# A change to a kernel

A Trainium2 kernel in raw Bass. Each change is traced through the code before it is run; then its result is given, and at the end why.

## The inputs

From the reference program:

~~~python
kernel_name = 'mk_flamingo_gated_d1_seqx_r4_d19e44'
~~~

The reference program's inputs, by name, type and shape:

~~~text
x: float32 [4, 512, 256]
ctx_768: float32 [4, 1024, 192]
g_xattn: float32 [1]
g_ffn: float32 [1]
L0_xattn_Wq: float32 [256, 256]
L0_xattn_bq: float32 [256]
L0_xattn_Wk: float32 [192, 256]
L0_xattn_bk: float32 [256]
L0_xattn_Wv: float32 [192, 256]
L0_xattn_bv: float32 [256]
L0_xattn_Wo: float32 [256, 256]
L0_xattn_bo: float32 [256]
L0_ffn_norm_weight: float32 [256]
L0_ffn_router_w: float32 [8, 256]
L0_ffn_sw1: float32 [256, 1024]
L0_ffn_sb1: float32 [1024]
L0_ffn_sw2: float32 [1024, 256]
L0_ffn_sb2: float32 [256]
L0_ffn_ew1: float32 [8, 256, 1024]
L0_ffn_eb1: float32 [8, 1024]
L0_ffn_ew2: float32 [8, 1024, 256]
L0_ffn_eb2: float32 [8, 256]
~~~

## The kernel

This version passes the check below. Parts that the changes do not touch are left out, as marked.

~~~python
from contextlib import ExitStack
import concourse.bass as bass
from concourse import mybir
ALU = mybir.AluOpType
ACT = mybir.ActivationFunctionType
AX = mybir.AxisListType
F32 = mybir.dt.float32
F32R = mybir.dt.float32r
BF16 = mybir.dt.bfloat16
I32 = mybir.dt.int32
U32 = mybir.dt.uint32
P = 128
LN_EPS, RMS_EPS, TOP_EPS = 1e-5, 1e-8, 1e-6
Z_LOW, Z_HIGH = -88.7, 16.635533
CLAMP = 10000.0
LOGIT_SAFE, V_SAFE = 40.0, 1e24
COMBINE_E = [13, 13, 14, 14, 15, 15]
AHEAD = 6
def flamingo_block(nc, x, ctx_kv, g_xattn, g_ffn, wq, bq, wk, bk, wv, bv, wo, bo,
                   norm_w, router_w, sw1, sb1, sw2, sb2, ew1, eb1, ew2, eb2, out):
    B, NQ, D = x.shape
    _, NK, CK = ctx_kv.shape
    E, _, H = ew1.shape
    HEADS, DH = 16, 16
    PH = P // DH
    SCALE = float(DH) ** -0.5
    QT = NQ // P
    T = B * QT
    KT = NK // P
    KD = D // P
    CH = CK // 2
    HM = H // P
    GROUPS = HEADS // 4
    CHUNK = 2 * P
    SHARED = B * NQ // CHUNK
    SLOTS = (2 * B * NQ - E) // CHUNK + E
    CAP = B * NQ + CHUNK
    S, R = "shared", "routed"
    CHUNKS = [(S, c) for c in range(AHEAD)] + [(R, j) for j in range(SLOTS)] + [(S, c) for c in range(AHEAD, SHARED)]
    SETS = SLOTS + 2
    def set_of(i):
        kind, c = CHUNKS[i]
        return c + 1 if kind == R else 0 if c < AHEAD else SETS - 1
    def last_of(s):
        return max(i for i in range(len(CHUNKS)) if set_of(i) == s)
    PASSES = ((0, 0), (0, 1), (1, 0))
    ROWS = 64 + len(PASSES) * DH
    DEEP = 4
    x_t = x.rearrange("b (t p) d -> b p t d", p=P)
    ctx_t = ctx_kv.rearrange("b (t p) c -> b p t c", p=P)
    out_t = out.rearrange("b (t p) d -> (b t) p d", p=P)
    k_rows = nc.dram_tensor("k_rows", (B, 2, D, NK), F32).ap()
    q_rows = nc.dram_tensor("q_rows", (B, 2, D, NQ), F32).ap()
    slot_x = nc.dram_tensor("slot_x", (E * CAP, D + 1), F32).ap()
    y_tok = nc.dram_tensor("y_tok", (2 * B * NQ + CHUNK, D), F32).ap()
    maxima = nc.dram_tensor("maxima", (B, HEADS // 2, P, 2 * NQ), F32).ap()
    b1_cols = nc.dram_tensor("b1_cols", (E + 1, P, HM), F32).ap()
    with ExitStack() as top:
        def sem(name):
            return top.enter_context(nc.semaphore(name))
        def sb(name, shape, dt=F32, scope=top):
            return scope.enter_context(nc.sbuf_tensor(name, shape, dt))
        x_sb = sb("x_sb", [P, T, D])
        normed = sb("normed", [P, T, D + 1])
        wo_p = [sb(f"wo_p{i}", [P, KD, D], F32R) for i in range(2)]
        ident = sb("ident", [P, P])
        before = sb("before", [P, P])
        ones = sb("ones", [P, P])
        bo_bc = sb("bo_bc", [P, D])
        tanh_g = sb("tanh_g", [P, 2])
        g_bc = sb("g_bc", [P, 2])
        rw_t = sb("rw_t", [P, KD, E])
        iota_e = sb("iota_e", [P, E])
        iota_s = sb("iota_s", [P, SLOTS])
        stat6 = sb("stat6", [P, QT, 6])
        mv = sb("mv", [P, 2, QT, 2])
        rs = sb("rs", [P, 4, QT])
        ra = sb("ra", [P, QT])
        rt = sb("rt", [P, QT])
        ms = sb("ms", [P, QT])
        half_neg = sb("half_neg", [P, QT])
        z_all = sb("z_all", [P, T, 2])
        e_all = sb("e_all", [P, 2, T])
        r_all = sb("r_all", [P, 2, T])
        dest = sb("dest", [P, 2, T], U32)
        flag = sb("flag", [1, 1], I32)
        one = ExitStack()
        k_stack = sb("k_stack", [P, HEADS // 2, NK], F32R, one)
        q_stack = sb("q_stack", [P, HEADS // 2, 2, NQ], F32R, one)
        v_sb = [sb(f"v{n}", [P, KT, HEADS, DH + 1], F32, one) for n in range(B)]
        qkv = ExitStack()
        ctx_raw = sb("ctx_raw", [P, KT, CK], F32, qkv)
        ctx_p = [sb(f"ctx_p{i}", [CH, 2, NK], F32R, qkv) for i in range(2)]
        xn_p = [sb(f"xn_p{i}", [P, KD, NQ], F32R, qkv) for i in range(2)]
        wq_p = [sb(f"wq_p{i}", [P, KD, D], F32R, qkv) for i in range(2)]
        wk_p = [sb(f"wk_p{i}", [CH, 2, D], F32R, qkv) for i in range(2)]
        wv_p = [sb(f"wv_p{i}", [CH, 2, D], F32R, qkv) for i in range(2)]
        bv_bc = sb("bv_bc", [P, 2, D], F32, qkv)
        qk_col = sb("qk_col", [P, 2 * KD], F32, qkv)
        bq_col, bk_col = qk_col[:, 0:KD], qk_col[:, KD:2 * KD]
        head_of = sb("head_of", [P, HEADS + PH], F32R, qkv)
        junk = sb("junk", [P, 512], BF16, qkv)
        v_ss = sb("v_ss", [P, B, KT // 2], F32, qkv)
        norm2 = sb("norm2", [HEADS, B, 3], I32, qkv)
        k_max = sb("k_max", [HEADS, B], F32, qkv)
        qk_max = sb("qk_max", [HEADS, B], F32, qkv)
        checks = sb("checks", [P, 2], F32, qkv)
        v_ok = sb("v_ok", [P, B, KT // 2], F32, qkv)
        raw = ExitStack()
        w_raw = sb("w_raw", [P, 4, 512], F32, raw)
        bias_rows = sb("bias_rows", [P, P], F32, raw)
        b1_all = sb("b1_all", [P, E + 1, HM], F32, raw)
        rw_rows = sb("rw_rows", [E, D], F32, raw)
        head_f = sb("head_f", [P, HEADS + PH], F32, raw)
        raw.close()
        stage_s = [sb(f"stage_s{i}", [P, 512], F32R, qkv) for i in range(DEEP)]
        stage_p = [[sb(f"stage_p{i}{j}", [P, 512], F32R, qkv) for j in range(2)] for i in range(DEEP)]
        qkv.close()
        prob = [[sb(f"prob{k}{i}", [P, 2, NQ], F32, one) for i in range(2)] for k in range(2)]
        clip = [sb(f"clip{i}", [P, 2, NQ], F32, one) for i in range(2)]
        high = [sb(f"high{i}", [P, 2, NQ], F32, one) for i in range(2)]
        is_num = sb("is_num", [P, 2, NQ], F32, one)
        keep = sb("keep", [P, 2], F32, one)
        after_at = ExitStack()
        o_t = sb("o_t", [P, GROUPS, NQ], F32, after_at)
        on = [sb(f"on{i}", [P, HEADS, DH], F32, after_at) for i in range(2)]
        on_p = [[sb(f"on_p{i}{j}", [P, KD, P], F32R, after_at) for j in range(2)] for i in range(2)]
        r_sum = sb("r_sum", [P, HEADS], F32, after_at)
        n_t = sb("n_t", [P, QT, KD, P], F32, after_at)
        nw_bc = sb("nw_bc", [P, D], F32, after_at)
        second = sb("second", [P, QT, D + 1], F32, after_at)
        logits = sb("logits", [P, QT, E], F32, after_at)
        z_c = sb("z_c", [P, QT, E], F32, after_at)
        z_top = sb("z_top", [P, QT, 8], F32, after_at)
        e_top = sb("e_top", [P, QT, 8], U32, after_at)
        mask = [sb(f"mask{i}", [P, QT, E], F32, after_at) for i in range(2)]
        mask_s = sb("mask_s", [P, QT, E], F32, after_at)
        upto = sb("upto", [P, QT + 1, E], F32, after_at)
        pos = sb("pos", [P, QT, E], F32, after_at)
        pick = sb("pick", [P, QT, E], F32, after_at)
        dest_f = sb("dest_f", [P, 2, QT], F32, after_at)
        n_i = sb("n_i", [P, E], I32, after_at)
        n_s = sb("n_s", [P, E], I32, after_at)
        n_slots = sb("n_slots", [P, E], F32, after_at)
        scan = sb("scan", [P, E], F32, after_at)
        scan_2 = sb("scan_2", [P, E], F32, after_at)
        reached = sb("reached", [P, SLOTS, E - 1], F32, after_at)
        pad_f = sb("pad_f", [P, E], F32, after_at)
        last_slot = sb("last_slot", [P, 1], F32, after_at)
        slot_n = sb("slot_n", [P, SLOTS], F32, after_at)
        slot_ef = sb("slot_ef", [P, SLOTS], F32, after_at)
        slot_1st = sb("slot_1st", [P, SLOTS], F32, after_at)
        after_at.close()
        one.close()
        two = ExitStack()
        raw_0 = [sb(f"w{i}_raw0", [P, 2048], F32, two) for i in (1, 2)]
        h_p0 = [sb(f"h_p0{j}", [P, HM, CHUNK], F32R, two) for j in range(2)]
        w1_p0 = [sb(f"w1_p0{j}", [P, KD, H], F32R, two) for j in range(2)]
        h_p1 = [sb(f"h_p1{j}", [P, HM, CHUNK], F32R, two) for j in range(2)]
        w2_p0 = [sb(f"w2_p0{j}", [P, HM, D], F32R, two) for j in range(2)]
        xt_p = [[sb(f"xt_p{i}{j}", [P, KD, CHUNK], F32R, two) for j in range(2)] for i in range(2)]
        h_f = [sb(f"h_f{i}", [P, 2, CHUNK], F32, two) for i in range(2)]
        y_sb = [sb(f"y_sb{i}", [P, 2, D], F32, two) for i in range(2)]
        h_p = [h_p0, h_p1]
        set_0 = dict(raw=raw_0, w1=w1_p0, w2=w2_p0)
        b1_sb = [sb(f"b1_sb{i}", [P, HM], F32, two) for i in range(3)]
        b2_sb = [sb(f"b2_sb{i}", [P, D], F32, two) for i in range(3)]
        zero_rows = sb("zero_rows", [P, 2, D + 1], F32, two)
        y_row = [sb(f"y_row{i}", [P, 2], U32, two) for i in range(4)]
        first = sb("first", [P, E + 1], F32, two)
        first_row = sb("first_row", [P, E], F32, two)
        pad_row = sb("pad_row", [P, E], I32, two)
        slot_e = sb("slot_e", [P, SLOTS], I32, two)
        slot_row = sb("slot_row", [P, SLOTS], I32, two)
        s_top = sb("s_top", [P, T, 2], F32, two)
        s_sum = sb("s_sum", [P, T], F32, two)
        w_top = sb("w_top", [P, T, 2], F32, two)
        x_in = [sb(f"x_in{i}", [P, 2, D + 1], F32, two) for i in range(2)]
        last_1 = ExitStack()
        y_all = [sb(f"y_all{i}", [P, T, D], F32, last_1) for i in range(2)]
        last_1.close()
        set_1 = dict(raw=[sb(f"w{i}_raw1", [P, 2048], F32, two) for i in (1, 2)],
                     w1=[sb(f"w1_p1{j}", [P, KD, H], F32R, two) for j in range(2)],
                     w2=[sb(f"w2_p1{j}", [P, HM, D], F32R, two) for j in range(2)])
        w1_raw = [w["raw"][0][:, :].rearrange("p (k h) -> p k h", k=KD) for w in (set_0, set_1)]
        w2_raw = [w["raw"][1][:, :].rearrange("p (k d) -> p k d", k=HM) for w in (set_0, set_1)]
        w1_p, w2_p = [[w[name] for w in (set_0, set_1)] for name in ("w1", "w2")]
        two.close()
        sc = [top.enter_context(nc.psum_tensor(f"sc{i}", [P, 2, 512], F32)) for i in range(3)]
        pv = top.enter_context(nc.psum_tensor("pv", [P, 512], F32))
        mb = top.enter_context(nc.psum_tensor("mb", [P, 512], F32))
# ... lines 192 to 225 left out
        slow_keep = sem("slow_keep")
        slow_logits = sem("slow_logits")
        stage_out = [sem(f"stage_out{i}") for i in range(DEEP)]
        stack_in = [sem(f"stack_in{h}") for h in range(2)]
        scores_done = sem("scores_done")
        exp_done = sem("exp_done")
        pv_done = sem("pv_done")
# ... lines 233 to 258 left out
        TX, TC, Q, K, V, N = range(6)
        PREP = []
# ... lines 261 to 272 left out
        FILLS = len(PREP)
        STAGED = [(n, kind, j) for n, kind, j in PREP if kind in (Q, K)]
        STAGES = len(STAGED)
        BY_ACT = (TX, TC, Q, K, V)
        def acts(f):
            return sum(kind in BY_ACT for _, kind, _ in PREP[:f + 1])
        def at(n, kind, j):
            return PREP.index((n, kind, j))
        def outs(i, s):
            return 32 * ((s - i + DEEP - 1) // DEEP)
        def stores(i, before_chunk):
            return sum(kind == R for k, (kind, _) in enumerate(CHUNKS) if k % 2 == i and k < before_chunk)
        def prep_bank(f):
            f %= 8
            return sc[f // 2][:, f % 2, :] if f < 6 else pv[:, :] if f == 6 else mb[:, :]
        def norm_staged(n, which):
            return [STAGED.index((n, Q, m) if which == 2 else (n, K, 2 * which + m)) for m in range(KD)]
        def norm_of(s):
            n, kind, j = STAGED[s]
            return at(n, N, 2 if kind == Q else j // 2)
        T1, T2, T3, T4, T5, T6 = range(6)
        POST = ((T1, 0), (T1, 1), (T2, 0), (T1, 2), (T2, 1), (T3, 0), (T1, 3), (T2, 2),
                (T3, 1), (T2, 3), (T3, 2), (T3, 3), (T4, 0), (T4, 1), (T5, 0), (T5, 1), (T6, 0))
        EARLY = 12
        WS = GROUPS * KT
        POST_AT = list(range(EARLY)) + [18, 19, 20, 21, 26]
        NORM_AT = 16
        X, EIGHTHS = "x", 8
        LAST_AT = list(range(EARLY)) + [17, 18, 19, 20, 23]
        LAST_NORM, SLOTS_AT = 14, 30
        COMBINE_AT = [EIGHTHS * (AHEAD + SLOTS) + k for k in COMBINE_E]
        W1_LOW_AT = 1
        def turn_at(i):
            return 5 if i == AHEAD - 1 else 3
        MB = [(X, 0)]
        for at_e in range(len(CHUNKS) * EIGHTHS):
            MB += [(B - 1, i) for i, when in enumerate(LAST_AT) if when == at_e]
            if at_e % EIGHTHS == turn_at(at_e // EIGHTHS) and at_e // EIGHTHS + 1 < len(CHUNKS):
                MB += [(X, at_e // EIGHTHS + 1)]
        SPLIT_1, SPLIT_2 = B * WS - 10, B * WS - 8
        FIRST_X = (B - 1) * len(POST) + 1
        def mb_bank(k):
            return mb[:, :] if k <= FIRST_X or (k - FIRST_X) % 2 == 0 else sc[2][:, 1, :]
        def result_bank(i):
            return pv[:, :] if i % 2 == 0 else sc[2][:, 0, :]
        def mb_count(what):
            return (B - 1) * len(POST) + MB.index(what) + 1
        STACK = 4 * len(PASSES) * 16
        def post_slot(b, s):
            return POST_AT.index(s) if b > 0 and s in POST_AT else None
        def after(n, kind, t):
            i = POST.index((kind, t))
            return n * len(POST) + i + 1 if n < B - 1 else mb_count((n, i))
        CHECKS = HEADS * B + P * B * KT // 2
        def hps(f):
            return sc[f % 4 // 2][:, f % 2, :].rearrange("p (r n) -> p r n", r=2)
        block = top.enter_context(nc.Block())
        @block.sync
        def _(sp):
            def load(dst, src, done):
                sp.dma_start(dst, src).then_inc(done, 16)
# ... lines 334 to 341 left out
            def write_rows(s):
                n, kind, j = STAGED[s]
                m, half = (j, 0) if kind == Q else (j % 2, j // 2)
                rows = (q_rows if kind == Q else k_rows)[n]
                for part in range(2):
                    if part == 0:
                        sp.wait_ge(act_read, acts(at(*STAGED[s])))
                    else:
                        sp.wait_ge(dve_read, at(*STAGED[s]) + 1)
                    sp.dma_start(rows[part, m * P:(m + 1) * P, half * 512:half * 512 + 512],
                                 stage_p[s % DEEP][part][:, :].bitcast(F32)).then_inc(stage_out[s % DEEP], 16)
            def stack_loads(n, h, done):
                pairs = slice(4 * h, 4 * h + 4)
                return [(stack[64 * a + DH * blk:64 * a + DH * blk + DH, pairs, :].bitcast(F32),
                         rows[n, part].rearrange("(pair a d) n -> a d pair n", a=2, d=DH)[a, :, pairs, :], done)
                        for blk, parts in enumerate(((0, 0), (0, 1), (1, 0))) for a in range(2)
                        for rows, stack, part in ((k_rows, k_stack, parts[0]), (q_rows, q_stack[:, :, a], parts[1]))]
            def load_stacks(n, h, done):
                for dst, src, done in stack_loads(n, h, done):
                    load(dst, src, done)
            def next_stacks(n, h):
                sp.wait_ge(scores_done, 2 * KT * ((n - 1) * GROUPS + 2 * h + 2))
                load_stacks(n, h, stack_in[h])
            written = max(norm_staged(0, 2)) + 1
# ... lines 366 to 382 left out
            with sp.If(held < CHECKS):
                pair = 0
                for n in range(B):
                    for g in range(GROUPS):
                        if n >= 1 and g % 2 == 0:
                            sp.wait_ge(slow_scores, 2 * KT * ((n - 1) * GROUPS + g + 2))
                            load_stacks(n, g // 2, slow_stack)
# ... lines 390 to 397 left out
                for n in range(B):
                    for g in range(GROUPS):
                        for i in range(2):
                            if n or g:
                                sp.wait_ge(slow_logits, 2 * KT * (n * GROUPS + g))
                            sp.dma_start(high[i][:, :, :].rearrange("p a n -> p (a n)"),
                                         maxima[n, 2 * g + i]).then_inc(slow_max_in[i], 16)
                        if n + 1 < B and g % 2:
                            next_stacks(n + 1, g // 2)
            with sp.Else():
# ... lines 408 to 410 left out
            def load_w1(s):
                m1 = sw1
                if 0 < s < SETS - 1:
                    e = sp.value_load(slot_e[0:1, s - 1:s], min_val=0, max_val=E - 1)
                    m1 = ew1[bass.ds(e, 1)].rearrange("e d h -> (e d) h")
                if s >= 2:
                    sp.wait_ge(w1_hi, s - 1)
                    sp.wait_ge(w1_lo, s - 1)
                sp.dma_start(w1_raw[s % 2], m1.rearrange("(k p) h -> p k h", p=P)).then_inc(raw1_in[s % 2], 16)
            def load_w2(s):
                m2 = sw2
                if 0 < s < SETS - 1:
                    e = sp.value_load(slot_e[0:1, s - 1:s], min_val=0, max_val=E - 1)
                    m2 = ew2[bass.ds(e, 1)].rearrange("e h d -> (e h) d")
                if s >= 2:
                    sp.wait_ge(w2_hi, s - 1)
                    sp.wait_ge(w2_lo, s - 1)
                sp.dma_start(w2_raw[s % 2], m2.rearrange("(k p) d -> p k d", p=P)).then_inc(raw2_in[s % 2], 16)
            def load_biases(s):
                c1, c2 = b1_cols[0], sb2.rearrange("(a n) -> a n", a=1)
                if 0 < s < SETS - 1:
                    e = sp.value_load(slot_e[0:1, s - 1:s], min_val=0, max_val=E - 1)
                    c1 = b1_cols[1:E + 1][bass.ds(e, 1)].rearrange("e p m -> (e p) m")
                    c2 = eb2[bass.ds(e, 1), :]
                if s >= 3:
                    sp.wait_ge(relu_done, HM // 2 * (last_of(s - 3) + 1))
                    sp.wait_ge(y_read, last_of(s - 3) + 1)
                sp.dma_start(b1_sb[s % 3][:, :], c1).then_inc(biases_in[s % 3], 16)
                sp.dma_start(b2_sb[s % 3][:, :], c2.to_broadcast([P, D])).then_inc(biases_in[s % 3], 16)
            def load_slot(j):
                row = sp.value_load(slot_row[0:1, j:j + 1], min_val=0, max_val=E * CAP - CHUNK)
                if j >= 2:
                    sp.wait_ge(post_read, mb_count((X, CHUNKS.index((R, j - 2)))))
                sp.dma_start(x_in[j % 2][:, :, :],
                             slot_x[bass.ds(row, CHUNK), :].rearrange("(t p) d -> p t d", p=P)
                             ).then_inc(x_in_done[j % 2], 16)
            sp.wait_ge(scores_done, 2 * KT * (B * GROUPS - 2))
            load_w1(0)
            load_w2(0)
# ... lines 450 to 484 left out
        def _(pool):
            count = [0]
            def step(ins):
                count[0] += 1
                ins.then_inc(pool_step, 1)
                pool.wait_ge(pool_step, count[0])
            step(nc.gpsimd.memset(ident[:, :], 0.0))
            step(nc.gpsimd.affine_select(out=ident[:, :], in_=ident[:, :], compare_op=ALU.not_equal,
                                         fill=1.0, base=0, pattern=[[-1, P]], channel_multiplier=1))
            step(nc.gpsimd.memset(head_f[:, :], 1.0))
            step(nc.gpsimd.affine_select(out=head_f[:, :], in_=head_f[:, :], compare_op=ALU.is_ge,
                                         fill=0.0, base=PH * DH, pattern=[[-DH, HEADS + PH]], channel_multiplier=1))
            step(nc.gpsimd.affine_select(out=head_f[:, :], in_=head_f[:, :], compare_op=ALU.is_ge,
                                         fill=0.0, base=DH - 1 - PH * DH, pattern=[[DH, HEADS + PH]],
                                         channel_multiplier=-1))
            step(nc.gpsimd.memset(half_neg[:, :], -0.5))
            nc.gpsimd.tensor_copy(head_of[:, :], head_f[:, :]).then_inc(ident_set, 1)
            pool.wait_ge(ident_set, 1)
            def rsqrt(which, src, eps):
                step(nc.gpsimd.tensor_scalar(ra[:, :], src, eps, None, ALU.add))
                step(nc.gpsimd.tensor_tensor(rs[:, which, :], ra[:, :], half_neg[:, :], ALU.pow))
                step(nc.gpsimd.tensor_tensor(rt[:, :], rs[:, which, :], rs[:, which, :], ALU.mult))
                step(nc.gpsimd.tensor_tensor(rt[:, :], rt[:, :], ra[:, :], ALU.mult))
                step(nc.gpsimd.tensor_scalar(rt[:, :], rt[:, :], -0.5, 1.5, ALU.mult, ALU.add))
                return nc.gpsimd.tensor_tensor(rs[:, which, :], rs[:, which, :], rt[:, :], ALU.mult)
            rounds = [0]
            def wait_stats():
                rounds[0] += 1
                pool.wait_ge(stats_done, rounds[0])
            def norm_x(n):
                wait_stats()
                rsqrt(0, mv[:, 0, :, 1], LN_EPS).then_inc(rstd_done, 1)
                pool.wait_ge(rstd_done, rounds[0])
            def norm_mlp(n):
                wait_stats()
                var = mv[:, 1, :, 1]
                step(rsqrt(1, var, LN_EPS))
                step(nc.gpsimd.tensor_tensor(ms[:, :], rs[:, 1, :], rs[:, 1, :], ALU.mult))
                step(nc.gpsimd.tensor_tensor(ms[:, :], ms[:, :], var, ALU.mult))
                step(rsqrt(2, ms[:, :], RMS_EPS))
                nc.gpsimd.tensor_tensor(rs[:, 3, :], rs[:, 1, :], rs[:, 2, :], ALU.mult).then_inc(rstd_done, 1)
                pool.wait_ge(rstd_done, rounds[0])
            norm_x(0)
            step(nc.gpsimd.memset(q_stack[0:64, :, 1, :].bitcast(F32), 0.0))
            step(nc.gpsimd.memset(q_stack[32:64, :, 0, :].bitcast(F32), 0.0))
            step(nc.gpsimd.memset(k_stack[32:64, :, :].bitcast(F32), 0.0))
            nc.gpsimd.memset(q_stack[64:P, :, 0, :].bitcast(F32), 0.0).then_inc(zeros_set, 1)
            pool.wait_ge(zeros_set, 1)
            step(nc.gpsimd.memset(before[:, :], 1.0))
            step(nc.gpsimd.affine_select(out=before[:, :], in_=before[:, :], compare_op=ALU.is_gt,
                                         fill=0.0, base=0, pattern=[[1, P]], channel_multiplier=-1))
            step(nc.gpsimd.memset(ones[:, :], 1.0))
            step(nc.gpsimd.iota(iota_e[:, :], pattern=[[1, E]], base=0, channel_multiplier=0,
                                allow_small_or_imprecise_dtypes=True))
            step(nc.gpsimd.iota(iota_s[:, :], pattern=[[1, SLOTS]], base=0, channel_multiplier=0,
                                allow_small_or_imprecise_dtypes=True))
            step(nc.gpsimd.iota(normed[:, :, D].bitcast(I32), pattern=[[P, T]], base=0, channel_multiplier=1))
            for v in v_sb:
                step(nc.gpsimd.memset(v[:, :, :, DH:DH + 1], 1.0))
            pool.nop().then_inc(consts_set, 1)
            for n in range(1, B):
                norm_x(n)
            pool.wait_ge(tanh_done, 1)
            step(nc.gpsimd.tensor_scalar(bo_bc[:, :], bo_bc[:, :], tanh_g[:, 0:1], None, ALU.mult))
            for n in range(B):
                pool.wait_ge(xn_done, n + 1)
                at_rows = x_sb[:, n * QT:(n + 1) * QT, :]
                nc.gpsimd.tensor_tensor(at_rows, at_rows, bo_bc[:, :].unsqueeze(1).to_broadcast([P, QT, D]),
                                        ALU.add).then_inc(bo_added, 1)
            pool.wait_ge(flag_done, 1)
            held = pool.value_load(flag[0:1, 0:1], min_val=0, max_val=CHECKS)
            with pool.If(held < CHECKS):
                for pair in range(B * GROUPS * 2):
                    pool.wait_ge(slow_high, pair + 1)
                    both = high[pair % 2][:, :, :].rearrange("p a n -> p (a n)")
                    nc.gpsimd.partition_all_reduce(both, both, P, bass.bass_isa.ReduceOp.max).then_inc(slow_max, 1)
                pool.wait_ge(slow_num, 1)
                nc.gpsimd.partition_all_reduce(keep[:, 1:2], keep[:, 0:1], P,
                                               bass.bass_isa.ReduceOp.max).then_inc(slow_keep, 1)
            with pool.Else():
                pass
            def w2_low(s):
                pool.wait_ge(w2_hi, s + 1)
                if s >= 2:
                    pool.wait_ge(y_done, last_of(s - 2) + 1)
                nc.gpsimd.tensor_tensor(w2_p[s % 2][1][:, :, :], w2_raw[s % 2],
                                        w2_p[s % 2][0][:, :, :].bitcast(F32), ALU.subtract).then_inc(w2_lo, 1)
            def scatter_y(i):
                pool.wait_ge(y_read, i + 1)
                if i > AHEAD:
                    pool.wait_ge(y_out[(i - 1) % 2], 32 * stores((i - 1) % 2, i))
                for t in range(2):
                    pool.indirect_dma_start(out=y_tok, out_offset=bass.IndirectOffsetOnAxis(ap=y_row[i % 4][:, t:t + 1], axis=0),
                                            in_=y_sb[i % 2][:, t, :], in_offset=None).then_inc(y_out[i % 2], 16)
            for n in range(B):
                norm_mlp(n)
                if n == B - 2:
                    w2_low(0)
                pool.wait_ge(dest_done, n + 1)
                for t in range(n * QT, (n + 1) * QT):
                    for c in range(2):
                        pool.indirect_dma_start(out=slot_x, out_offset=bass.IndirectOffsetOnAxis(ap=dest[:, c, t:t + 1], axis=0),
                                                in_=normed[:, t, :] if c == 0 else second[:, t - n * QT, :],
                                                in_offset=None).then_inc(scattered, 16)
            for s in range(1, SETS):
                i = AHEAD + s - 3
                if i >= AHEAD:
                    scatter_y(i)
                w2_low(s)
            scatter_y(AHEAD + SLOTS - 1)
        @block.scalar
        def _(act):
            def row(v):
                return v.rearrange("(a n) -> a n", a=1).to_broadcast([P, v.shape[0]])
            nb = HM * (E + 1)
            for dst, src in ((bias_rows[nb:nb + KD, :], bq.rearrange("(k p) -> k p", p=P)),
                             (bias_rows[nb + KD:nb + 2 * KD, :], bk.rearrange("(k p) -> k p", p=P)),
                             (bias_rows[0:HM, :], sb1.rearrange("(m p) -> m p", p=P)),
                             (bias_rows[HM:nb, :], eb1.rearrange("e (m p) -> (e m) p", p=P)),
                             (rw_rows[:, :], router_w)):
                act.dma_start(dst, src).then_inc(loaded_bias, 16)
            for dst, src in ((bv_bc[:, 0, :], row(bv)), (bv_bc[:, 1, :], row(bv)), (bo_bc[:, :], row(bo)),
                             (g_bc[:, 0:1], row(g_xattn)), (g_bc[:, 1:2], row(g_ffn))):
                act.dma_start(dst, src).then_inc(loaded_small, 16)
            act.wait_ge(b1_read, 2)
            act.dma_start(b1_cols.rearrange("s p m -> p s m"), b1_all[:, :, :]).then_inc(b1_out, 16)
            s = 0
            for f, (n, kind, j) in enumerate(PREP):
                if kind == N:
                    continue
                act.wait_ge(fill_done, f + 1)
                bank = prep_bank(f)
                if kind == TX:
                    last = nc.scalar.activation(xn_p[0][:, j, :], bank, ACT.Copy)
                elif kind == TC:
                    k, half = j % 2, j // 2
                    last = nc.scalar.activation(ctx_p[0][:, k, half * 512:half * 512 + 512],
                                                bank[0:CH, :], ACT.Copy)
                elif kind == V:
                    act.wait_ge(act_read, acts(f) - 1)
                    last = nc.scalar.activation(junk[:, :], bank, ACT.Square, accum_out=v_ss[:, n, j:j + 1])
                else:
                    bias = bq_col[:, j:j + 1] if kind == Q else bk_col[:, j % 2:j % 2 + 1]
                    if s == 0:
                        act.wait_ge(b1_out, 16)
                        act.wait_ge(w_split, 4)
                    if s >= DEEP:
                        act.wait_ge(fill_done, norm_of(s - DEEP) + 1)
                        act.wait_ge(stage_out[s % DEEP], outs(s % DEEP, s))
                    nc.scalar.activation(stage_s[s % DEEP][:, :], bank, ACT.Square, bias=bias)
                    last = nc.scalar.activation(stage_p[s % DEEP][0][:, :], bank, ACT.Identity, bias=bias)
                    s += 1
                last.then_inc(act_read, 1)
                if (kind, j) == (TC, 3) and n + 1 < B:
                    act.dma_start(ctx_raw[:, :, :], ctx_t[n + 1]).then_inc(loaded_ctx, 16)
            act.wait_ge(loaded_small, 16 * 5)
            nc.scalar.activation(tanh_g[:, :], g_bc[:, :], ACT.Tanh).then_inc(tanh_done, 1)
            def w1_high(s):
                act.wait_ge(raw1_in[s % 2], 16 * (s // 2 + 1))
                if s >= 2:
                    act.wait_ge(h_done, HM // 2 * (last_of(s - 2) + 1))
                nc.scalar.activation(w1_p[s % 2][0][:, :, :], w1_raw[s % 2], ACT.Copy).then_inc(w1_hi, 1)
            def w2_high(s):
                act.wait_ge(raw2_in[s % 2], 16 * (s // 2 + 1))
                if s >= 2:
                    act.wait_ge(y_done, last_of(s - 2) + 1)
                nc.scalar.activation(w2_p[s % 2][0][:, :, :], w2_raw[s % 2], ACT.Copy).then_inc(w2_hi, 1)
            def exponentials(ready):
                for u in range(2 * B * WS):
                    w = u // 2
                    if u == 2 * SPLIT_1:
                        w1_high(0)
                    if u == 2 * SPLIT_2:
                        w2_high(0)
                    act.wait_ge(ready, u + 1)
                    if w >= 2:
                        act.wait_ge(pv_done, w - 1)
                    if ready is scores_done:
                        nc.scalar.activation(prob[w % 2][u % 2][:, :, :], sc[u % 3][:, :, :], ACT.Exp,
                                             scale=SCALE).then_inc(exp_done, 1)
                    else:
                        nc.scalar.activation(prob[w % 2][u % 2][:, :, :], clip[u % 2][:, :, :],
                                             ACT.Exp).then_inc(exp_done, 1)
            act.wait_ge(flag_done, 1)
            held = act.value_load(flag[0:1, 0:1], min_val=0, max_val=CHECKS)
            with act.If(held < CHECKS):
                exponentials(slow_logits)
            with act.Else():
                exponentials(scores_done)
            for i, (chunk, c) in enumerate(CHUNKS):
                s = set_of(i)
                act.wait_ge(biases_in[s % 3], 32 * (s // 3 + 1))
                for q in range(HM // 2):
                    f = i * (HM // 2) + q
                    act.wait_ge(h_done, f + 1)
                    if f >= 2:
                        act.wait_ge(h_split, f - 1)
                    for m in (2 * q, 2 * q + 1):
                        last = nc.scalar.activation(h_f[f % 2][:, m % 2, :], hps(f)[:, m % 2, :], ACT.Relu,
                                                    bias=b1_sb[s % 3][:, m:m + 1])
                    if chunk == S:
                        for m in (2 * q, 2 * q + 1):
                            last = nc.scalar.activation(h_p[i % 2][0][:, m, :], hps(f)[:, m % 2, :], ACT.Relu,
                                                        bias=b1_sb[s % 3][:, m:m + 1])
                    last.then_inc(relu_done, 1)
                    if q == 1 and i == last_of(s) and s + 1 < SETS:
                        w1_high(s + 1)
                    if q == 2 and s > 0 and set_of(i - 1) != s:
                        w2_high(s)
                    if q == 3 and i == AHEAD:
                        act.wait_ge(dest_done, B)
                        nc.scalar.activation(s_top[:, :, :], z_all[:, :, :], ACT.Exp, scale=-1.0).then_inc(exp_z, 1)
        @block.vector
        def _(dve):
            v = nc.vector
            count = [0]
            def step(ins):
                count[0] += 1
                ins.then_inc(dve_step, 1)
                return count[0]
            def settle():
                dve.wait_ge(dve_step, count[0])
            def split(hi, lo, src):
                step(v.tensor_copy(hi, src))
                settle()
                return v.tensor_tensor(lo, src, hi.bitcast(F32), ALU.subtract)
            fill = [0]
            def filled():
                if fill[0]:
                    dve.wait_ge(post_read, fill[0])
                fill[0] += 1
                dve.wait_ge(post_done, fill[0])
                return mb_bank(fill[0])
            def stats(which, tile, t):
                step(v.bn_stats(stat6[:, t, :], x_sb[:, tile, :]))
                settle()
                return v.bn_aggr(mv[:, which, t, :], stat6[:, t, :])
            stat_rounds = [0]
            def ln_x_stats(n):
                dve.wait_ge(loaded_x[n], 16)
                for t in range(QT):
                    last = stats(0, n * QT + t, t)
                    if t < QT - 1:
                        step(last)
                last.then_inc(stats_done, 1)
                stat_rounds[0] += 1
            def ln_x(n):
                dve.wait_ge(rstd_done, stat_rounds[0])
                for t in range(QT):
                    last = v.tensor_scalar(normed[:, n * QT + t, 0:D], x_sb[:, n * QT + t, :], mv[:, 0, t, 0:1],
                                           rs[:, 0, t:t + 1], ALU.subtract, ALU.mult)
                    if t < QT - 1:
                        step(last)
                last.then_inc(xn_done, 1)
            def prep(f):
                n, kind, j = PREP[f]
                bank = prep_bank(f)
                if kind == N:
                    dve.wait_ge(fill_done, f + 1)
                else:
                    dve.wait_ge(act_read, acts(f))
                if kind == TX:
                    last = v.tensor_tensor(xn_p[1][:, j, :], bank, xn_p[0][:, j, :].bitcast(F32), ALU.subtract)
                elif kind == TC:
                    k, cols = j % 2, slice(j // 2 * 512, j // 2 * 512 + 512)
                    last = v.tensor_tensor(ctx_p[1][:, k, cols], bank[0:CH, :], ctx_p[0][:, k, cols].bitcast(F32),
                                           ALU.subtract)
                elif kind == N:
                    last = v.tensor_reduce(norm2[:, n, j:j + 1], bank[0:HEADS, :].bitcast(I32), AX.X,
                                           ALU.max)
                elif kind == V:
                    last = v.tensor_tensor(v_sb[n][:, 2 * j:2 * j + 2, :, 0:DH].rearrange("p t h d -> p (t h) d"),
                                           bank.rearrange("p (h d) -> p h d", d=DH),
                                           bv_bc[:, :, :].rearrange("p t (h d) -> p (t h) d", d=DH), ALU.add)
                else:
                    s = STAGED.index((n, kind, j))
                    if s >= DEEP:
                        dve.wait_ge(stage_out[s % DEEP], outs(s % DEEP, s))
                    bias = bq_col[:, j:j + 1] if kind == Q else bk_col[:, j % 2:j % 2 + 1]
                    last = v.scalar_tensor_tensor(stage_p[s % DEEP][1][:, :], bank, bias,
                                                  stage_p[s % DEEP][0][:, :].bitcast(F32), ALU.add, ALU.subtract)
                last.then_inc(dve_read, 1)
            def check():
                dve.wait_ge(dve_read, FILLS)
                step(v.tensor_tensor(k_max[:, :].bitcast(I32), norm2[:, :, 0], norm2[:, :, 1], ALU.max))
                step(v.memset(checks[:, :], 0.0))
                settle()
                step(v.tensor_tensor(qk_max[:, :], k_max[:, :], norm2[:, :, 2].bitcast(F32), ALU.mult))
                settle()
                step(v.tensor_scalar(qk_max[:, :], qk_max[:, :], (LOGIT_SAFE / SCALE) ** 2, None, ALU.is_le))
                settle()
                step(v.tensor_reduce(checks[0:HEADS, 0:1], qk_max[:, :], AX.X, ALU.add))
                step(v.tensor_scalar(v_ok[:, :, :], v_ss[:, :, :], V_SAFE, None, ALU.is_le))
                settle()
                v.tensor_reduce(checks[:, 1:2], v_ok[:, :, :], AX.XY, ALU.add).then_inc(checks_done, 1)
                dve.wait_ge(checks_sum, 1)
                v.tensor_reduce(checks[0:1, 0:1], mb[0:1, 0:2], AX.X, ALU.add).then_inc(checks_done, 1)
                dve.wait_ge(checks_done, 2)
                step(v.memset(pv[:, :], 0.0))
                for i in range(DEEP):
                    dve.wait_ge(stage_out[i], outs(i, STAGES))
                v.tensor_copy(flag[:, :], checks[0:1, 0:1]).then_inc(flag_done, 1)
            def post(n, i):
                kind, t = POST[i]
                bank = filled()
                tile = n * QT + t
                if kind == T1:
                    o4 = bank[:, :].rearrange("p (h c) -> p h c", h=HEADS)
                    step(v.reciprocal(r_sum[:, :], o4[:, :, DH]))
                    settle()
                    v.tensor_tensor(on[t % 2][:, :, :], o4[:, :, 0:DH],
                                    r_sum[:, :].unsqueeze(2).to_broadcast([P, HEADS, DH]),
                                    ALU.mult).then_inc(post_read, 1)
                elif kind == T2:
                    src = bank[:, 0:KD * P].rearrange("p (k n) -> p k n", k=KD)
                    split(on_p[t % 2][0][:, :, :], on_p[t % 2][1][:, :, :], src).then_inc(post_read, 1)
                elif kind == T3:
                    dve.wait_ge(bo_added, n + 1)
                    v.scalar_tensor_tensor(x_sb[:, tile, :], bank[:, 0:D], tanh_g[:, 0:1],
                                           x_sb[:, tile, :], ALU.mult, ALU.add).then_inc(post_read, 1)
                    dve.wait_ge(post_read, fill[0])
                    last = stats(1, tile, t)
                    if t < QT - 1:
                        step(last)
                    else:
                        last.then_inc(stats_done, 1)
                        stat_rounds[0] += 1
                elif kind == T4:
                    v.tensor_copy(n_t[:, 2 * t:2 * t + 2, :, :], bank[:, :].rearrange("p (t k n) -> p t k n", t=2, k=KD)
                                  ).then_inc(post_read, 1)
                elif kind == T5:
                    v.tensor_copy(logits[:, 2 * t:2 * t + 2, :],
                                  bank[:, 0:2 * E].rearrange("p (t e) -> p t e", t=2)).then_inc(post_read, 1)
                    if t == 1:
                        dve.wait_ge(post_read, fill[0])
                        top_two(n)
                else:
                    places(n, bank)
            def top_two(n):
                rows = slice(n * QT, (n + 1) * QT)
                step(v.tensor_scalar(z_c[:, :, :], logits[:, :, :], Z_LOW, Z_HIGH, ALU.max, ALU.min))
                settle()
                for t in range(QT):
                    step(v.max(z_top[:, t, :], z_c[:, t, :]))
                settle()
                for t in range(QT):
                    step(v.max_index(e_top[:, t, :], z_top[:, t, :], z_c[:, t, :]))
                step(v.tensor_copy(z_all[:, rows, :], z_top[:, :, 0:2]))
                settle()
                step(v.tensor_copy(e_all[:, :, rows].rearrange("p c t -> p t c"), e_top[:, :, 0:2]))
                settle()
                for c in range(2):
                    step(v.tensor_tensor(mask[c][:, :, :], iota_e[:, :].unsqueeze(1).to_broadcast([P, QT, E]),
                                         e_all[:, c, rows].unsqueeze(2).to_broadcast([P, QT, E]), ALU.is_equal))
# ... lines 839 to 909 left out
            def norm_mlp(n):
                dve.wait_ge(rstd_done, stat_rounds[0])
                dve.wait_ge(loaded_nw, 16)
                for t in range(QT):
                    step(v.tensor_scalar(normed[:, n * QT + t, 0:D], x_sb[:, n * QT + t, :], mv[:, 1, t, 0:1],
                                         rs[:, 3, t:t + 1], ALU.subtract, ALU.mult))
                settle()
                at_rows = normed[:, n * QT:(n + 1) * QT, 0:D]
                v.tensor_tensor(at_rows, at_rows, nw_bc[:, :].unsqueeze(1).to_broadcast([P, QT, D]),
                                ALU.mult).then_inc(normed_done, 1)
# ... lines 920 to 930 left out
            for f, (n, kind, j) in enumerate(PREP):
                if (kind, j) == (TC, 2):
                    ln_x(n)
                if n + 1 < B and (kind, j) == (V, 3):
                    ln_x_stats(n + 1)
                prep(f)
# ... lines 937 to 939 left out
            def heads_out(b, g):
                at = b * GROUPS + g
                dve.wait_ge(pv_done, (at + 1) * KT)
                v.tensor_copy(o_t[:, g, :], pv[:, :]).then_inc(pv_read, 1)
            def split_x(i):
                bank = filled()
                if CHUNKS[i][0] == R:
                    dve.wait_ge(y_out[i % 2], 32 * stores(i % 2, i - 3))
                    step(v.tensor_copy(y_row[i % 4][:, :], x_in[CHUNKS[i][1] % 2][:, :, D].bitcast(U32)))
                if i >= 2:
                    dve.wait_ge(h_done, (i - 1) * HM // 2)
                src = bank[:, :].rearrange("p (k n) -> p k n", k=KD)
                split(xt_p[i % 2][0][:, :, :], xt_p[i % 2][1][:, :, :], src).then_inc(post_read, 1)
            def w1_low(s):
                dve.wait_ge(w1_hi, s + 1)
                v.tensor_tensor(w1_p[s % 2][1][:, :, :], w1_raw[s % 2],
                                w1_p[s % 2][0][:, :, :].bitcast(F32), ALU.subtract).then_inc(w1_lo, 1)
            def fast_attention():
                for b in range(B):
                    for s in range(WS):
                        if (i := post_slot(b, s)) is not None:
                            post(b - 1, i)
                        if b >= 1 and s == NORM_AT:
                            norm_mlp(b - 1)
                        if b * WS + s == SPLIT_1 + 2:
                            w1_low(0)
                        if b * WS + s == B * WS - 1:
# ... lines 967 to 969 left out
            def general_attention():
                slow = [0]
                def slowly(ins):
                    slow[0] += 1
                    ins.then_inc(slow_step, 1)
                    dve.wait_ge(slow_step, slow[0])
# ... lines 976 to 999 left out
                for b in range(B):
                    for s in range(WS):
                        w = b * WS + s
                        for i in range(2):
                            u = 2 * w + i
                            if s % KT == 0:
                                dve.wait_ge(slow_max_in[i], 16 * (b * GROUPS + s // KT + 1))
                                slowly(v.tensor_scalar(high[i][:, :, :], high[i][:, :, :], keep[:, 0:1], None, ALU.mult))
                            dve.wait_ge(scores_done, u + 1)
                            if u >= 2:
                                dve.wait_ge(exp_done, u - 1)
# ... lines 1011 to 1013 left out
                            v.tensor_tensor(clip[i][:, :, :], clip[i][:, :, :], high[i][:, :, :],
                                            ALU.subtract).then_inc(slow_logits, 1)
                        if w == B * WS - 1:
                            w1_low(0)
# ... lines 1018 to 1049 left out
            def split_h(i, q):
                f = i * (HM // 2) + q
                dve.wait_ge(relu_done, f + 1)
                hi, lo = (h_p[i % 2][k][:, 2 * q:2 * q + 2, :] for k in range(2))
                if CHUNKS[i][0] == R:
                    last = split(hi, lo, h_f[f % 2][:, :, :])
                else:
                    last = v.tensor_tensor(lo, h_f[f % 2][:, :, :], hi.bitcast(F32), ALU.subtract)
                last.then_inc(h_split, 1)
# ... lines 1059 to 1075 left out
            def combine(t):
                dve.wait_ge(gathered[t // 4], 32)
                for i in range(2):
                    last = v.scalar_tensor_tensor(x_sb[:, t, :], y_all[i][:, t, :], w_top[:, t, i:i + 1],
                                                  x_sb[:, t, :], ALU.mult, ALU.add)
                    if i == 0:
                        step(last)
                        settle()
                last.then_inc(combined, 1)
# ... lines 1085 to 1090 left out
            for i in range(len(CHUNKS)):
                s = set_of(i)
                for q in range(EIGHTHS):
# ... lines 1094 to 1099 left out
                    if at_e == SLOTS_AT:
                        dve.wait_ge(dest_done, B)
                        slots()
                    if q == turn_at(i) and i + 1 < len(CHUNKS):
                        split_x(i + 1)
                    if q < HM // 2:
                        split_h(i, q)
                    if q == W1_LOW_AT and i == last_of(s) and s + 1 < SETS:
                        w1_low(s + 1)
                    if i == AHEAD + 1 and q == 4:
                        weights_of_two()
                    for _ in range(COMBINE_AT.count(at_e)):
# ... lines 1112 to 1119 left out
        def _(pe):
            mm = nc.tensor.matmul
            def product(dst, lhs, rhs, parts=KD):
                todo = [(k, a, b) for k in range(parts) for a, b in PASSES]
                for i, (k, a, b) in enumerate(todo):
                    last = mm(dst, lhs(a, k), rhs(b, k), start=(i == 0), stop=(i == len(todo) - 1))
                return last
            fill = [0]
            def bank():
                fill[0] += 1
                last = fill[0] - (1 if fill[0] <= FIRST_X else 2)
                if last > 0 and fill[0] != FIRST_X + 1:
                    pe.wait_ge(post_read, last)
                return mb_bank(fill[0])
# ... lines 1134 to 1204 left out
            def score(dst, i, a, g, kt):
                return mm(dst[:, a, :], k_stack[0:ROWS, 2 * g + i, kt * P:(kt + 1) * P],
                          q_stack[0:ROWS, 2 * g + i, a, :], start=True, stop=True)
            def slow_at(b, g, i, kt):
                pair = (b * GROUPS + g) * 2 + i
                return 1 + pair * (1 + 5 * KT - 1) + 1 + 5 * (kt - 1) + 1
            def scores(w):
                b, g, kt = w // WS, w % WS // KT, w % KT
                if kt == 0:
                    pe.wait_ge(stack_in[g // 2], STACK * (b + 1))
                for i in range(2):
                    u = 2 * w + i
                    if u >= 3:
                        pe.wait_ge(exp_done, u - 2)
                    for a in range(2):
                        last = score(sc[u % 3], i, a, g, kt)
                    last.then_inc(scores_done, 1)
            def values(w):
                b, g, kt = w // WS, w % WS // KT, w % KT
                gg = b * GROUPS + g
                if kt == 0 and gg >= 1:
                    pe.wait_ge(pv_read, gg)
                pe.wait_ge(exp_done, 2 * w + 2)
                for j in range(4):
                    last = mm(pv[32 * j:32 * j + DH + 1, :], v_sb[b][:, kt, 4 * g + j, :],
                              prob[w % 2][j // 2][:, j % 2, :], start=(kt == 0), stop=(kt == KT - 1))
                last.then_inc(pv_done, 1)
# ... lines 1232 to 1259 left out
            def fast_attention():
                scores(0)
                for b in range(B):
                    for s in range(WS):
                        w = b * WS + s
                        if w + 1 < B * WS:
                            scores(w + 1)
                        values(w)
                        if (i := post_slot(b, s)) is not None:
                            post(b - 1, i)
                        if w == B * WS - 2:
                            turn_x(0)
# ... lines 1272 to 1336 left out
            for i in range(len(CHUNKS)):
                for q in range(EIGHTHS):
                    for k, when in enumerate(LAST_AT):
                        if when == EIGHTHS * i + q:
                            post(B - 1, k)
                    if q == turn_at(i) and i + 1 < len(CHUNKS):
                        turn_x(i + 1)
                    if q < HM // 2:
# ... lines 1345 to 1349 left out
_INS = ['x', 'ctx_768', 'g_xattn', 'g_ffn', 'L0_xattn_Wq', 'L0_xattn_bq', 'L0_xattn_Wk', 'L0_xattn_bk',
# ... lines 1351 to 1353 left out
def kernel(**inputs):
# ... lines 1355 to 1359 left out
    for name in _INS:
        a = np.ascontiguousarray(inputs[name])
        arrays[f"in_{name}"] = a
        args.append(nc.dram_tensor(f"in_{name}", a.shape, mybir.dt.from_np(a.dtype), kind="ExternalInput").ap())
    out = nc.dram_tensor("out", inputs["x"].shape, F32, kind="ExternalOutput").ap()
# ... lines 1365 to 1368 left out
~~~

## The check

Each version is built for the chip and then run in the instruction-level simulator with its race detector on. The run must end, and the outputs must be finite and agree with the reference within bounds. A version can fail by a data race, a semaphore race, a deadlock, NaN or inf, wrong values, a read of memory that it has not written, or a refusal by the build. The simulator fills memory that was never written with NaN and refuses most reads of bytes that still belong to an earlier tile.

## Change 1, to the kernel above

~~~diff
--- before.py
+++ after.py
@@ -652,9 +652,9 @@
             def exponentials(ready):
                 for u in range(2 * B * WS):
                     w = u // 2
-                    if u == 2 * SPLIT_1:
+                    if ready is scores_done and u == 2 * SPLIT_1:
                         w1_high(0)
-                    if u == 2 * SPLIT_2:
+                    if ready is scores_done and u == 2 * SPLIT_2:
                         w2_high(0)
                     act.wait_ge(ready, u + 1)
                     if w >= 2:
@@ -665,6 +665,9 @@
                     else:
                         nc.scalar.activation(prob[w % 2][u % 2][:, :, :], clip[u % 2][:, :, :],
                                              ACT.Exp).then_inc(exp_done, 1)
+                if ready is slow_logits:
+                    w1_high(0)
+                    w2_high(0)
             act.wait_ge(flag_done, 1)
             held = act.value_load(flag[0:1, 0:1], min_val=0, max_val=CHECKS)
             with act.If(held < CHECKS):
~~~

### Trace

1. Hunk by hunk.
   - Hunk 1: in `exponentials`, the calls `w1_high(0)` at `u == 2 * SPLIT_1` and `w2_high(0)` at `u == 2 * SPLIT_2` gain the condition `ready is scores_done`. Touched: ACT's reads of `w1_raw[0]`, `w2_raw[0]`, its writes of `w1_p[0][0]`, `w2_p[0][0]`, waits on `raw1_in[0]`, `raw2_in[0]`, increments of `w1_hi`, `w2_hi`.
   - Hunk 2: after the loop, `if ready is slow_logits:` makes both calls.

2. Is each split still issued once in each branch? The conditions are Python-level tests on the argument. `exponentials(scores_done)` in the Else branch keeps both calls at the old trips. `exponentials(slow_logits)` in the If branch loses them in the loop and gains them at the end. The names are assigned once each from `sem(...)`, so identity holds. `w1_hi` and `w2_hi` each still gain exactly one increment there, and later counts such as `dve.wait_ge(w1_hi, s + 1)` are unchanged. The fast branch emits the same instructions as before.

3. Sizes for the slow branch. Halves of 512 columns give NK = 1024, so KT = 8; GROUPS = 4; WS = 32. Calls move from trips B*32-10 and B*32-8 to after u = 2*B*32-1. Write L = B*32-1 for the last w.

4. Does DVE's wait for the split close a cycle? In `general_attention`, `if w == B * WS - 1: w1_low(0)` follows both `slow_logits` increments of trip L, and `w1_low(0)` waits `w1_hi >= 1`. ACT now reaches `w1_high(0)` only after exponentials 2L and 2L+1. These need `slow_logits` at 2L+1 and 2L+2: both clip subtractions stand before `w1_low(0)` on DVE's queue, so those counts arrive.

5. The same exponentials need `pv_done >= L-1`, that is values(L-2). That product needs `exp_done >= 2L-2`. DVE's own printed wait at u = 2L+1 is `exp_done >= 2L`, so this is already met. `values` also waits `pv_read` only at kt = 0; the last group begins at w = L-7. The exponential u = 2L-1, counted in `exp_done >= 2L`, belongs to w = L-1 and itself required `pv_done >= L-2`, so values(L-3) had finished. The last group's `pv_read` wait was therefore passed before DVE reached `w1_low(0)`; no later `heads_out` is needed.

6. Could PE stall between values(L-3) and values(L-2) on a DVE step behind `w1_low(0)`? PE's slow loop and DVE's posts there are left out. DVE has passed `scores_done >= 2L+2`, the last scores; if scores run one trip ahead, as in the printed `fast_attention`, values(L-2) precedes those on PE's queue. No printed line places such a wait in between, and the verdict does not assume one.

7. Is the raw weight present? SP's slow branch waits `slow_logits` at most 2*KT*(B*GROUPS-1), which is below 2L+2. After it, `scores_done >= 2*KT*(B*GROUPS-2)` and `load_w1(0)`, `load_w2(0)` carry no split wait, since s = 0. `raw1_in[0]` and `raw2_in[0]` reach 16 independently of ACT's end.

8. Does Pool hold up attention? Pool does `norm_mlp(B-2)`, then `w2_low(0)`, waiting `w2_hi >= 1`, now later. Its `rstd_done` increment comes before that wait, so DVE's `norm_mlp(B-2)` proceeds. Held behind it are batch B-2's scatters and `norm_mlp(B-1)`. `places` is left out, but scatters of batches up to B-3 were issued before this wait. ACT's last exponentials need none of the held work. Slow reductions are earlier on Pool's queue.

9. Does delay expose an overlay? In scope `two`, raw_0 (16 KiB) and h_p0 (16 KiB) cover k_stack's 32 KiB; w1_p0 covers q_stack pairs 0 to 3; w2_p0 covers the first v tensors. The DMA wait on scores of the last batch's first two groups is carried to ACT by `raw1_in`. Moving writes later adds time after the old readers. First readers of the weights follow `w1_hi`, `w1_lo`, `w2_hi`, `w2_lo`: the Pool and DVE lines show this; PE's are left out.

10. ACT neighbours: `w1_high(0)` and `w2_high(0)` read raw buffers and write other buffers than the preceding `prob` writes; nothing on that queue depends on their result. Operands are unchanged, SBUF to SBUF Copy, legal on ScalarE. The following chunk loop needs `h_done` anyway.

11. Weighing: the riskiest place is DVE's `w1_low(0)` against ACT's late `w1_high(0)`; it closes because `slow_logits` is incremented before that call and the `exp_done` wait proves the `pv` chain has advanced. The forecast is a pass, with residual doubt for the unseen slow loop on PE.

Verdict before the run: it passes the check (chance of passing: 91 in 100).

### Result

The version passed the check.

## Why change 1 passed

A near version deadlocked:

~~~text
DeadlockException: Deadlock detected!
simulate(): machine quiescent with 42 timeline(s) still parked — deadlock:
  core 0 I-11003: parked on SemWait { wait: SyncWait { sync_type: semaphore, id: 146, ant_name: Some("scores_done"), wait_mode: sem_ge_imm, wait_value: Some(239), wait_reg: None }, receive_overhead_ns: 11 }
  core 0 I-15800: parked on SemWait { wait: SyncWait { sync_type: semaphore, id: 147, ant_name: Some("exp_done"), wait_mode: sem_ge_imm, wait_value: Some(238), wait_reg: None }, receive_overhead_ns: 29 }
[cut]
~~~

From that version to this one:

~~~diff
--- before.py
+++ after.py
@@ -14,5 +14,5 @@
 Z_LOW, Z_HIGH = -88.7, 16.635533
 CLAMP = 10000.0
-LOGIT_SAFE, V_SAFE = 1.0, 1e24
+LOGIT_SAFE, V_SAFE = 40.0, 1e24
 COMBINE_E = [13, 13, 14, 14, 15, 15]
 AHEAD = 6
@@ -653,7 +653,7 @@
                 for u in range(2 * B * WS):
                     w = u // 2
-                    if u == 2 * SPLIT_1:
+                    if ready is scores_done and u == 2 * SPLIT_1:
                         w1_high(0)
-                    if u == 2 * SPLIT_2:
+                    if ready is scores_done and u == 2 * SPLIT_2:
                         w2_high(0)
                     act.wait_ge(ready, u + 1)
@@ -666,4 +666,7 @@
                         nc.scalar.activation(prob[w % 2][u % 2][:, :, :], clip[u % 2][:, :, :],
                                              ACT.Exp).then_inc(exp_done, 1)
+                if ready is slow_logits:
+                    w1_high(0)
+                    w2_high(0)
             act.wait_ge(flag_done, 1)
             held = act.value_load(flag[0:1, 0:1], min_val=0, max_val=CHECKS)
~~~

The place at risk is the slow branch's first weight load. On SP, `load_w1(0)` stands after the loop that fetches `maxima`, whose last trip waits `slow_logits` at `2 * KT * (n * GROUPS + g)`, or 64B-16. The near version split at `u == 2 * SPLIT_1`, u = 64B-20. There ACT waits in `w1_high(0)` for `raw1_in[0]`, which SP issues only past its loop.

The message fits B = 4. ACT stops at u = 236, leaving `exp_done` at 236; PE, likely in `values(118)`, needs 238; DVE, likely at u = 238, needs `scores_done` 239; SP needs `slow_logits` 240. `LOGIT_SAFE` of 1.0 sent that run into the slow branch.

Two things keep this version right. The `ready is slow_logits` calls come after the last exponential, so SP's 240 can be reached first. In the fast branch the loop emits the same instructions as before, and SP's load there waits only for `scores_done` 2*KT*(B*GROUPS-2) = 224.

The starting kernel is the near version with 40.0 and passed, so its run took the fast branch, which protected it. The repaired slow branch was not run in this pass.

The rule, from the code and matched by the message: an engine must not wait inside a loop for a load that its issuer sends only after later progress of that loop.

On a chip. No chip run of this version is shown, and a pass in the simulator leaves that open.

The trace in hindsight. Step 2 decides the run that passed: the fast branch is unchanged. Step 7 closes the real risk, since SP's highest wait, 240 for B = 4, is below the 256 exponentials. Step 11 ranked DVE's `w1_low(0)` as riskiest, though the near version's cycle ran through SP's `slow_logits` wait. Step 6 rested on left-out PE code and a conditional one-trip lookahead; the parked counts 239 and 238 suggest scores without lookahead, which leaves its conclusion standing. The result does not settle the doubt over the slow branch, which was not run; it confirms only the fast path.

To carry over. When a wait for a load is placed inside a compute loop, check in each runtime branch what the issuing queue must pass before it sends that load, and compare that count with the trip that waits. A pass shows only the branch the inputs selected.
